# Normalised graph convolution with residual, then top-2 mixture-of-experts feed-forward

A Trainium2 kernel in raw Bass, and a series of changes to it. Each change is traced through the code, then its result is given.

The kernel handles tokens in `NG` groups of four 128-row tiles: it normalises them, multiplies by the scaled adjacency and the graph weights, adds the residual, and stores `h1` to `out`. Each group is then normalised again, routed to its top two of eight experts, split into high and low fp16 parts, and scattered into `routed` by Pool. Expert tiles of 256 rows are loaded back, turned, passed through the SiLU-gated feed-forward and added into `out`; two of them run in every `tiles` step of the group loop and the rest in `tiles_after`. PE, ACT, DVE, Pool and SP each run their own program, and counting semaphores order them. PSUM banks 0 to 3 serve both the graph products and the expert tiles, bank 4 the router, bank 6 the transposes of expert rows.

## The inputs

The reference program's inputs, by name, type and shape:

~~~text
x: float32 [64, 128, 256]
adj: float32 [128, 128]
L0_gnn_weight: float32 [256, 256]
L0_gnn_bias: float32 [256]
L0_ffn_Wg: float32 [256, 8]
L0_ffn_bg: float32 [8]
L0_ffn_W1: float32 [8, 256, 512]
L0_ffn_W3: float32 [8, 256, 512]
L0_ffn_W2: float32 [8, 512, 256]
~~~

## The kernel

This version passes the check below. Parts that the changes do not touch are left out, as marked.

~~~python
from contextlib import ExitStack
import concourse.bass as bass
from concourse import mybir
ALU = mybir.AluOpType
ACT = mybir.ActivationFunctionType
F32 = mybir.dt.float32
F16 = mybir.dt.float16
BF16 = mybir.dt.bfloat16
I32 = mybir.dt.int32
U32 = mybir.dt.uint32
AX_X = mybir.AxisListType.X
MAX_OVER_PARTITIONS = bass.bass_isa.ReduceOp.max
P = 128
EPS = 1e-5
class Steps:
    def __init__(self, engine, semaphore):
        self.engine, self.semaphore, self.at, self.done = engine, semaphore, 0, 0
    def mark(self, instruction):
        instruction.then_inc(self.semaphore, 1)
        self.done += 1
    def wait(self):
        self.engine.wait_ge(self.semaphore, self.at + self.done)
    def link(self, instruction):
        self.mark(instruction)
        self.wait()
    def restart(self, at):
        self.at, self.done = at, 0
def build(nc, x, adj, gnn_w, gnn_b, wg, bg, w1, w3, w2, out):
    B, N, D = x.shape
    E, _, HID = w1.shape
    T = B * N
    TOP = 2
    assert N == P and D == 2 * P and HID == 4 * P and T % (4 * P) == 0
    KC = D // P
    HC = HID // P
    G = 4
    NG = T // (G * P)
    TILE = 2 * P
    NT = T * TOP // TILE + E - 1
    NTP = NT + 1
    REGION = T + TILE
    ROW = D + 8
    TOKEN, MARGIN, FIRST = D, D + 1, D + 2
    PIECE = KC * HID
    SLOT = 3 * PIECE
    PER_GROUP = G * P * TOP // TILE
    LEAD = 7
    ROUTED = LEAD - 1
    EARLY = ROUTED * PER_GROUP - (E - 1)
    PER_STEP = 2
    SQUARES, CUTS = 4, 4
    PAIR = 2
    FIRST_CUT = SQUARES
    assert HC * D == PIECE and PAIR * SQUARES == E and PAIR * CUTS == E and FIRST_CUT + CUTS == LEAD + 1
    INTERLEAVED = PER_STEP * (NG - 2 - LEAD)
    assert (NG - LEAD) % 2 == 1 and INTERLEAVED < EARLY and (NT - EARLY) % 2 == 0
    X_SCALE = 2.0 ** 11
    DVE_LINKS = {"cut": 36, "tiles": 36}
    ROUTER = 4
    DOWN = (5, 7)
    TURN = 6
    SUM = 7
    tokens_in = x.rearrange("b n d -> (b n) d")
    routed = nc.dram_tensor("routed", (E * REGION + TILE, ROW), F32).ap()
    with ExitStack() as ctx:
        def sb(name, shape, dt):
            return ctx.enter_context(nc.sbuf_tensor(name, shape, dt))
        def sem(name):
            return ctx.enter_context(nc.semaphore(name))
        bank = [ctx.enter_context(nc.psum_tensor(f"bank{i}", [P, 512], F32)) for i in range(8)]
# ... lines 71 to 228 left out
        y_ready = sem("y_ready")
        def phase1_steps(engine, step, between, steps=None):
            def pairs(n0, n1, kind):
                base = steps.at + steps.done if steps is not None else 0
                with engine.Fori(0, (n1 - n0) // 2) as i:
                    for k in range(2):
                        if steps is not None:
                            steps.restart(i * (2 * DVE_LINKS[kind]) + (base + k * DVE_LINKS[kind]))
                        step(i * 2 + (n0 + k), (n0 + k) % 2, kind)
                        assert steps is None or steps.done == DVE_LINKS[kind], (kind, steps.done)
                if steps is not None:
                    steps.restart(base + (n1 - n0) * DVE_LINKS[kind])
            for n in range(SQUARES):
                step(n, n % 2, "squares")
            step(SQUARES, SQUARES % 2, "scales")
            pairs(FIRST_CUT + 1, LEAD, "cut")
            step(LEAD, LEAD % 2, "cut")
            between()
            step(LEAD + 1, (LEAD + 1) % 2, "tiles")
            step(LEAD + 2, (LEAD + 2) % 2, "tiles")
            pairs(LEAD + 3, NG - 2, "tiles")
            step(NG - 2, (NG - 2) % 2, "tiles")
            step(NG - 1, (NG - 1) % 2, "last")
            step(NG, NG % 2, "end")
        def early(n, par, k):
            return (n - (LEAD + 1)) * PER_STEP + k, ((par - (LEAD + 1)) * PER_STEP + k) % 2
        def tiles_after(engine, tile, after_first, late=lambda: None):
            for i in range(INTERLEAVED, EARLY):
                tile(i, i % 2)
# ... lines 258 to 265 left out
        def is_first(n, k=1):
            return isinstance(n, int) and n < k
        block = ctx.enter_context(nc.Block())
        @block.sync
        def _(sp):
# ... lines 271 to 288 left out
            def load_tile(i, par):
# ... lines 290 to 293 left out
                sp.dma_start(xr[:, par, :, :],
                             routed[bass.ds(at, TILE), :].rearrange("(c p) w -> p c w", p=P)
                             ).then_inc(rows_loaded[par], 16)
            def step(n, par, kind):
                if kind == "squares":
                    load_weights(n)
                if kind != "end":
                    sp.wait_ge(h1_done, (n + 1) * G)
                    sp.dma_start(out[bass.ds(n * (G * P), G * P), :].rearrange("(t p) d -> p t d", p=P),
                                 h1[:, par, :, :]).then_inc(h1_stored[par], 16)
                    if not (isinstance(n, int) and n + 2 >= NG):
                        sp.dma_start(xg[:, par, :, :], tokens_in[bass.ds((n + 2) * (G * P), G * P), :].rearrange(
                            "(t p) d -> p t d", p=P)).then_inc(x_loaded[par], 16)
                if kind == "tiles":
                    for k in range(PER_STEP):
                        i, tile_par = early(n, par, k)
                        load_tile(i + 2, tile_par)
            def first_tiles():
                sp.wait_ge(tiles_ready, 1)
                for par in range(2):
                    sp.wait_ge(scattered[par], 16 * TOP * G * ((ROUTED + 1 - par) // 2))
                load_tile(0, 0)
                load_tile(1, 1)
# ... lines 317 to 333 left out
        def _(pool):
# ... lines 335 to 357 left out
            nc.gpsimd.iota(pad_rows[:, :, TOKEN].bitcast(I32), pattern=[[P, 2]], base=T,
                           channel_multiplier=1).then_inc(consts_ready, 1)
            pool.wait_ge(consts_ready, 1)
            pool.dma_start(routed[E * REGION:E * REGION + TILE, :].rearrange("(c p) w -> p c w", p=P),
                           pad_rows[:, :, :]).then_inc(blank_stored, 16)
            pool.dma_start(out[T:T + TILE, :].rearrange("(c p) d -> p c d", p=P),
                           pad_rows[:, :, 0:D]).then_inc(dump_stored, 16)
            def low_parts(n, par):
                for t in range(G):
                    pool.wait_ge(high_ready, n * G + t + 1)
                    nc.gpsimd.tensor_tensor(rows16[:, par, t, D:2 * D], xn2[:, par, t, :], rows16[:, par, t, 0:D],
                                            ALU.subtract).then_inc(low_ready, 1)
            def scatter(n, par):
                pool.wait_ge(low_ready, (n + 1) * G)
                pool.wait_ge(places_ready, n + 1)
                pool.sem_inc(pool_passed)
                for t in range(G):
                    for k in range(TOP):
                        pool.indirect_dma_start(
                            routed, bass.IndirectOffsetOnAxis(ap=slot_index[:, par, k, t:t + 1], axis=0),
                            rows[:, par, t, :], None).then_inc(scattered[par], 16)
            def add(i, par):
                pool.wait_ge(y_ready, i + 1)
                if not is_first(i):
                    pool.wait_ge(y_added, i * 32)
                pool.sem_inc(pool_passed)
                for c in range(2):
                    pool.indirect_dma_start(
                        out, bass.IndirectOffsetOnAxis(ap=target[:, par, c:c + 1], axis=0),
                        y[:, par, c, :], None, compute_op=ALU.add).then_inc(y_added, 16)
            def step(n, par, kind):
                if kind == "tiles":
                    low_parts(n - 1, 1 - par)
                    if is_first(n, LEAD + 2):
                        scatter(n - 2, par)
                    else:
                        i, tile_par = early(n, par, 0)
                        add(i - 1, 1 - tile_par)
                    add(*early(n, par, 0))
                    scatter(n - 1, 1 - par)
                    return
                if kind == "last":
                    low_parts(n - 1, 1 - par)
                    scatter(n - 1, 1 - par)
                    return
                if kind == "end":
                    low_parts(n - 1, 1 - par)
                    add(INTERLEAVED - 1, (INTERLEAVED - 1) % 2)
                    scatter(n - 1, 1 - par)
                    return
                if not is_first(n):
                    low_parts(n - 1, 1 - par)
                if not is_first(n, 2):
                    scatter(n - 2, par)
            def stored(groups):
                pool.wait_ge(dump_stored, 16)
                for par in range(2):
                    pool.wait_ge(h1_stored[par], 16 * groups // 2)
            phase1_steps(pool, step, lambda: stored(ROUTED))
            tiles_after(pool, add, lambda: None, lambda: stored(NG))
            pool.wait_ge(y_added, NT * 32)
        @block.scalar
        def _(act):
            act.wait_ge(degree_sum, 1)
            nc.scalar.activation(degree[:, 2:3], degree[:, 1:2], ACT.Sqrt).then_inc(degree_root, 1)
            def root(n, which, ready, done):
                act.wait_ge(ready, n + 1)
                nc.scalar.activation(std[:, which, :], mean_var[:, which, :, 1], ACT.Sqrt).then_inc(done, 1)
            def normalise1(n, par, tiles=range(G)):
                act.wait_ge(norm1_ready, n + 1)
                for t in tiles:
                    nc.scalar.activation(xn[:, par, t, :], xg[:, par, t, :], ACT.Identity,
                                         bias=shift[:, 0, t:t + 1], scale=inv_std[:, 0, t:t + 1]
                                         ).then_inc(xn_ready, 1)
            def turn_x(i, par):
                act.wait_ge(x_turned, i + 1)
                nc.scalar.copy(xt[:, par, :, :, :].rearrange("p a c s -> p (a c s)"),
                               bank[TURN][:, :].bitcast(F16)).then_inc(xt_ready, 1)
            def tile(i, par, turn_next=True, between=lambda hc: None):
                def high(hc):
                    act.wait_ge(hid_ready, i * HC + hc + 1)
                    nc.scalar.copy(hh[:, par, 0, hc, :], hid[:, hc, :]).then_inc(hid_high, 1)
                if not is_first(i, 2):
                    act.wait_ge(down_ready, i - 1)
                for hc in range(HC):
                    act.wait_ge(up_ready, i * HC + hc + 1)
                    if not (is_first(i) and hc < 2):
                        act.wait_ge(hid_ready, i * HC + hc - 1)
                    nc.scalar.activation(silu[:, hc % 2, :], bank[hc][:, 0:TILE], ACT.Silu,
                                         scale=silu_scale[:, 0:1]).then_inc(silu_ready, 1)
                    if hc >= 1:
                        high(hc - 1)
                    between(hc)
                high(HC - 1)
                if turn_next and not (isinstance(i, int) and i == NT - 1):
                    turn_x(i + 1, 1 - par)
                act.wait_ge(margin_ready, i + 1)
                nc.scalar.activation(tanh[:, par, :], margin[:, par, :], ACT.Tanh, scale=0.5).then_inc(tanh_ready, 1)
            def take_z(n, t):
                act.wait_ge(z_ready, n * G + t + 1)
                if not (is_first(n) and t < 2):
                    act.wait_ge(gnn_ready, n * G + t - 1)
                nc.scalar.copy(zt[:, t % 2, :], bank[t % 2][:, 0:D]).then_inc(zt_ready, 1)
            def take_xn2(n, t):
                act.wait_ge(turned2, n * G + t + 1)
                if not (is_first(n) and t < 2):
                    act.wait_ge(logits_ready, n * G + t - 1)
                nc.scalar.copy(xn2t[:, t % 2, :], bank[t % 2][:, 0:D]).then_inc(xn2t_ready, 1)
            def normalise2(n, par, tiles=range(G)):
                act.wait_ge(norm2_ready, n + 1)
                if not is_first(n, 2):
                    act.wait_ge(low_ready, (n - 1) * G)
                for t in tiles:
                    nc.scalar.activation(xn2[:, par, t, :], h1[:, par, t, :], ACT.Identity,
                                         bias=shift[:, 1, t:t + 1], scale=inv_std[:, 1, t:t + 1]
                                         ).then_inc(xn2_ready, 1)
            def high_parts(n, par, tiles=range(G)):
                if not is_first(n, 2):
                    act.wait_ge(scattered[par], (n - par) * (8 * TOP * G))
                for t in tiles:
                    act.wait_ge(xn2_ready, n * G + t + 1)
                    nc.scalar.copy(rows16[:, par, t, 0:D], xn2[:, par, t, :]).then_inc(high_ready, 1)
# ... lines 480 to 487 left out
            def cut_weights(n, pieces):
                for piece in pieces:
                    e, j = (n - FIRST_CUT) * PAIR + piece // 3, piece % 3
                    act.wait_ge(w_low, e * 3 + (j + 1))
                    nc.scalar.activation(halves[:, bass.ds(e * (2 * SLOT) + j * 2 * PIECE, PIECE)],
                                         weights[:, bass.ds((e + 1) * SLOT + j * PIECE, PIECE)],
                                         ACT.Identity, scale=w_scale[:, 0:1]).then_inc(w_high, 1)
            root(0, 0, stats1_ready, std1_ready)
            act.wait_ge(x_loaded[0], 16)
            normalise1(0, 0)
            def lead_step(n, par, kind):
                def cut(*pieces):
                    if kind in ("scales", "cut"):
                        cut_weights(n, pieces)
                def square(*pieces):
                    if kind == "squares":
                        square_weights(n, pieces)
                take_z(n, 0)
                take_z(n, 1)
                root(n + 1, 0, stats1_ready, std1_ready)
                if not is_first(n):
                    high_parts(n - 1, 1 - par, range(0, 2))
                take_z(n, 2)
                if kind == "cut":
                    cut(0)
                take_z(n, 3)
                if not is_first(n):
                    high_parts(n - 1, 1 - par, range(2, G))
                if kind == "cut":
                    cut(1)
                square((0, 0))
                normalise1(n + 1, 1 - par)
                if not is_first(n):
                    take_xn2(n - 1, 0)
                    take_xn2(n - 1, 1)
                root(n, 1, stats2_ready, std2_ready)
                if kind == "scales":
                    act.wait_ge(norm_ready, 1)
                    nc.scalar.activation(norm[:, 2:3], norm[:, 1:2], ACT.Sqrt).then_inc(root_ready, 1)
                square((0, 1))
                if not is_first(n):
                    take_xn2(n - 1, 2)
                    take_xn2(n - 1, 3)
                if kind == "scales":
                    cut(0, 1)
                cut(2, 3)
                normalise2(n, par)
                square((1, 0), (1, 1))
                cut(4, 5)
            def step(n, par, kind):
                if kind == "last":
                    take_z(n, 0)
                    take_z(n, 1)
                    root(n - 1, 1, stats2_ready, std2_ready)
                    take_z(n, 2)
                    take_z(n, 3)
                    normalise2(n - 1, 1 - par)
                    take_xn2(n - 1, 0)
                    take_xn2(n - 1, 1)
                    root(n, 1, stats2_ready, std2_ready)
                    take_xn2(n - 1, 2)
                    take_xn2(n - 1, 3)
                    normalise2(n, par)
                    high_parts(n - 1, 1 - par)
                elif kind == "end":
                    take_xn2(n - 1, 0)
                    take_xn2(n - 1, 1)
                    turn_x(INTERLEAVED, INTERLEAVED % 2)
                    take_xn2(n - 1, 2)
                    take_xn2(n - 1, 3)
                    high_parts(n - 1, 1 - par)
                elif kind == "tiles":
                    def fill(hc):
                        if not is_first(n, LEAD + 2):
                            normalise2(n - 1, 1 - par, [hc])
                    take_z(n, 0)
                    take_z(n, 1)
                    if not is_first(n, LEAD + 2):
                        root(n - 1, 1, stats2_ready, std2_ready)
                    take_z(n, 2)
                    take_z(n, 3)
                    root(n + 1, 0, stats1_ready, std1_ready)
                    turn_x(*early(n, par, 0))
                    tile(*early(n, par, 0), False, fill)
                    take_xn2(n - 1, 0)
                    take_xn2(n - 1, 1)
                    turn_x(*early(n, par, 1))
                    take_xn2(n - 1, 2)
                    take_xn2(n - 1, 3)
                    high_parts(n - 1, 1 - par)
                    tile(*early(n, par, 1), False, lambda hc: normalise1(n + 1, 1 - par, [hc]))
                else:
                    lead_step(n, par, kind)
            phase1_steps(act, step, lambda: None)
            tiles_after(act, tile, lambda: None)
        @block.vector
        def _(dve):
            steps = Steps(dve, dve_step)
            link, mark = steps.link, steps.mark
            dve.wait_ge(adj_loaded, 16)
            link(nc.vector.tensor_reduce(degree[:, 0:1], adj_sb[:, :], AX_X, ALU.add))
            nc.vector.tensor_scalar(degree[:, 1:2], degree[:, 0:1], 2.0 ** -126, None, ALU.max).then_inc(degree_sum, 1)
            mark(nc.vector.tensor_scalar(degree[:, 0:1], degree[:, 0:1], 0.0, None, ALU.is_gt))
            dve.wait_ge(degree_root, 1)
            link(nc.vector.reciprocal(degree[:, 3:4], degree[:, 2:3]))
            link(nc.vector.tensor_tensor(degree[:, 1:2], degree[:, 3:4], degree[:, 0:1], ALU.mult))
            nc.vector.tensor_scalar(adj_sb[:, :], adj_sb[:, :], degree[:, 1:2], None, ALU.mult
                                    ).then_inc(adj_half, 1)
            dve.wait_ge(gnn_loaded, 32)
            for j in range(2):
                link(nc.vector.tensor_copy(bias_cut[:, j, :], bias_row[:, j, :]))
                link(nc.vector.tensor_tensor(bias_row[:, j + 1, :], bias_row[:, j, :], bias_cut[:, j, :],
                                             ALU.subtract))
            nc.vector.tensor_copy(bias_cut[:, 2, :], bias_row[:, 2, :]).then_inc(bias_cut_ready, 1)
            dve.wait_ge(router_loaded, 32)
            nc.vector.tensor_scalar(wg_scaled[:, :, :], wg_sb[:, :, :], 1.0 / X_SCALE, None, ALU.mult)
            dve.wait_ge(adj_turned, 1)
            nc.vector.tensor_scalar(adj_t[:, :], bank[TURN][:, 0:P], degree[:, 1:2], None, ALU.mult
# ... lines 606 to 612 left out
            def statistics1(n, par):
                dve.wait_ge(x_loaded[par], ((n - par) * 8) + 16)
                for t in range(G):
                    mark(nc.vector.bn_stats(stats[:, 0, t, :], xg[:, par, t, :]))
                steps.wait()
                dve.sem_inc(dve_passed)
                stats_of(xg, 0, stats1_ready)
            def inverse(n, which, std_ready, ready, scale):
                dve.wait_ge(std_ready, n + 1)
                link(nc.vector.reciprocal(inv_std[:, which, :], std[:, which, :]))
                if scale != 1.0:
                    link(nc.vector.tensor_scalar(inv_std[:, which, :], inv_std[:, which, :], scale, None, ALU.mult))
                nc.vector.scalar_tensor_tensor(shift[:, which, :], mean_var[:, which, :, 0], -1.0,
                                               inv_std[:, which, :], ALU.mult, ALU.mult).then_inc(ready, 1)
            def residual(n, par, tiles=range(G)):
                if not is_first(n, 2):
                    dve.wait_ge(h1_stored[par], (n - par) * 8)
                for t in tiles:
                    dve.wait_ge(gnn_ready, n * G + t + 1)
                    nc.vector.tensor_tensor(h1[:, par, t, :], bank[2 + t % 2][:, 0:D], xg[:, par, t, :], ALU.add
                                            ).then_inc(h1_done, 1)
                    if t >= 1:
                        dve.wait_ge(h1_done, n * G + t)
                        mark(nc.vector.bn_stats(stats[:, 1, t - 1, :], h1[:, par, t - 1, :]))
                if G - 1 not in tiles:
                    return
                dve.wait_ge(h1_done, n * G + G)
                mark(nc.vector.bn_stats(stats[:, 1, G - 1, :], h1[:, par, G - 1, :]))
                steps.wait()
                dve.sem_inc(dve_passed)
                stats_of(h1, 1, stats2_ready)
            def route(n, par):
                dve.wait_ge(logits_ready, (n + 1) * G)
                nc.vector.tensor_tensor(
                    logits[:, :, :], bank[ROUTER][:, 0:G * E].rearrange("p (t e) -> p t e", t=G),
                    bg_sb[:, :].unsqueeze(1).to_broadcast([P, G, E]), ALU.add).then_inc(logits_taken, 1)
                dve.wait_ge(logits_taken, n + 1)
                dve.sem_inc(dve_passed)
                for t in range(G):
                    mark(nc.vector.max(top8[:, t, :], logits[:, t, :]))
                steps.wait()
                dve.sem_inc(dve_passed)
                for t in range(G):
                    mark(nc.vector.max_index(top_index[:, t, :], top8[:, t, :], logits[:, t, :]))
                steps.wait()
                for k in range(TOP):
                    mark(nc.vector.tensor_tensor(onehot[:, k, :, :],
                                                 expert_no[:, :].unsqueeze(1).to_broadcast([P, G, E]),
                                                 top_index[:, :, k].unsqueeze(2).to_broadcast([P, G, E]),
                                                 ALU.is_equal))
                steps.wait()
                if not is_first(n, 2):
                    dve.wait_ge(scattered[par], (n - par) * (8 * TOP * G))
                nc.vector.tensor_tensor(picks[:, :, :], onehot[:, 0, :, :], onehot[:, 1, :, :], ALU.add
                                        ).then_inc(picks_ready, 1)
                nc.vector.tensor_tensor(rows[:, par, :, MARGIN], top8[:, :, 0], top8[:, :, 1], ALU.subtract)
                nc.vector.tensor_copy(rows[:, par, :, FIRST], top_index[:, :, 0])
                mark(nc.vector.tensor_copy(rows[:, par, :, TOKEN].bitcast(I32), token[:, :]))
                dve.wait_ge(picks_ready, n + 1)
                link(nc.vector.tensor_reduce(picks_sum[:, :], picks[:, :, :].rearrange("p t e -> p e t"),
                                             AX_X, ALU.add))
                mark(nc.vector.tensor_scalar(token[:, :], token[:, :], G * P, None, ALU.add))
                if not is_first(n):
                    dve.wait_ge(running_ready, n)
                nc.vector.tensor_tensor(running[:, 1 - par, :], running[:, par, :], picks_sum[:, :], ALU.add
                                        ).then_inc(running_ready, 1)
            def places(n, par):
                dve.wait_ge(before_ready, n + 1)
                link(nc.vector.tensor_tensor(place[:, :, :], bank[ROUTER][:, 0:G * E].rearrange("p (t e) -> p t e", t=G),
                                             region_of[:, :].unsqueeze(1).to_broadcast([P, G, E]), ALU.add))
                for k in range(TOP):
                    mark(nc.vector.tensor_tensor(place_of[:, k, :, :], onehot[:, k, :, :], place[:, :, :], ALU.mult))
                steps.wait()
                link(nc.vector.tensor_reduce(slot_of[:, :, :], place_of[:, :, :, :], AX_X, ALU.add))
                nc.vector.tensor_copy(slot_index[:, par, :, :], slot_of[:, :, :]).then_inc(places_ready, 1)
# ... lines 688 to 756 left out
            def read_meta(i, par):
# ... lines 758 to 764 left out
                nc.vector.scalar_tensor_tensor(margin[:, par, :], own[:, par, :], 1.0, xr[:, par, :, MARGIN],
                                               ALU.subtract, ALU.mult).then_inc(margin_ready, 1)
            def tile(i, par, turn_next=True):
                def low(hc):
                    dve.wait_ge(hid_high, i * HC + hc + 1)
                    nc.vector.tensor_tensor(hh[:, par, 1, hc, :], hid[:, hc, :], hh[:, par, 0, hc, :],
                                            ALU.subtract).then_inc(hid_low, 1)
                for hc in range(HC):
                    dve.wait_ge(silu_ready, i * HC + hc + 1)
                    if not is_first(i):
                        dve.wait_ge(hid_low, (i - 1) * HC + hc + 1)
                    nc.vector.scalar_tensor_tensor(hid[:, hc, :], bank[hc][:, TILE:2 * TILE], up_scale[:, 0:1],
                                                   silu[:, hc % 2, :], ALU.mult, ALU.mult).then_inc(hid_ready, 1)
                    if hc >= 1:
                        low(hc - 1)
                low(HC - 1)
                read_meta(i, par)
                if not is_first(i):
                    scale_y(i - 1, 1 - par)
                dve.wait_ge(tanh_ready, i + 1)
                nc.vector.tensor_scalar(gate[:, par, :], tanh[:, par, :], 1.0, y_scale[:, 0:1], ALU.add, ALU.mult
                                        ).then_inc(gate_ready, 1)
# ... lines 787 to 794 left out
            statistics1(0, 0)
            inverse(0, 0, std1_ready, norm1_ready, 1.0)
            def lead_step(n, par, kind):
                def low(*pieces):
                    if kind in ("scales", "cut"):
                        low_weights(n, pieces)
                def square(k):
                    if kind != "squares":
                        return
                    dve.wait_ge(w_loaded[n], 48 * PAIR)
                    if n >= 1:
                        dve.wait_ge(squares_summed, n)
                    piece = weights[:, (n * PAIR + k + 2) * SLOT - PIECE:(n * PAIR + k + 2) * SLOT]
                    nc.vector.tensor_tensor(squares[:, k, SLOT - PIECE:SLOT], piece, piece, ALU.mult
                                            ).then_inc(squares_dve, 1)
                statistics1(n + 1, 1 - par)
                if not is_first(n, 2):
                    route(n - 2, par)
                inverse(n + 1, 0, std1_ready, norm1_ready, 1.0)
                residual(n, par, range(0, 2))
                if not is_first(n, 2):
                    places(n - 2, par)
                if kind == "cut":
                    low(0)
                square(0)
                if kind == "scales":
                    dve.wait_ge(squares_summed, SQUARES)
                    nc.vector.tensor_reduce(norm[:, 0:1], bank[SUM][:, :], AX_X, ALU.max).then_inc(sum_taken, 1)
                    dve.wait_ge(sum_taken, 1)
                    nc.vector.tensor_scalar(norm[:, 1:2], norm[:, 0:1], 1.05, 2.0 ** -60, ALU.mult, ALU.max
                                            ).then_inc(norm_ready, 1)
                residual(n, par, range(2, G))
                inverse(n, 1, std2_ready, norm2_ready, X_SCALE)
                square(1)
                if kind == "scales":
                    scales()
                    low(0)
                low(1, 2, 3, 4, 5)
            def step(n, par, kind):
                if kind == "last":
                    inverse(n - 1, 1, std2_ready, norm2_ready, X_SCALE)
                    residual(n, par)
                    inverse(n, 1, std2_ready, norm2_ready, X_SCALE)
                    route(n - 1, 1 - par)
                    places(n - 1, 1 - par)
                elif kind == "end":
                    route(n - 1, 1 - par)
                elif kind == "tiles":
                    residual(n, par, range(0, 2))
                    if not is_first(n, LEAD + 2):
                        inverse(n - 1, 1, std2_ready, norm2_ready, X_SCALE)
                    statistics1(n + 1, 1 - par)
                    if is_first(n, LEAD + 2):
                        places(n - 2, par)
                    residual(n, par, range(2, G))
                    inverse(n + 1, 0, std1_ready, norm1_ready, 1.0)
                    tile(*early(n, par, 0))
                    route(n - 1, 1 - par)
                    tile(*early(n, par, 1))
                    places(n - 1, 1 - par)
                else:
                    lead_step(n, par, kind)
            def table_and_route():
                early_table()
                route(LEAD - 1, (LEAD - 1) % 2)
            def places_and_table():
                places(NG - 1, (NG - 1) % 2)
                late_table()
            phase1_steps(dve, step, table_and_route, steps)
            tiles_after(dve, tile, places_and_table)
            scale_y(NT - 1, (NT - 1) % 2)
        @block.tensor
        def _(pe):
            pe.wait_ge(consts_ready, 1)
            pe.wait_ge(adj_half, 1)
            nc.tensor.transpose(bank[TURN][:, 0:P], adj_sb[:, :], ident32[:, :]).then_inc(adj_turned, 1)
            pe.wait_ge(setup_ready, 1)
            pe.wait_ge(bias_moved, 48)
            def z(n, par, t):
                pe.wait_ge(xn_ready, n * G + t + 1)
                for c in range(KC):
                    mm = nc.tensor.matmul(bank[t % 2][:, c * P:(c + 1) * P], xn[:, par, t, c * P:(c + 1) * P],
                                          adj_t[:, :], start=True, stop=True)
                mm.then_inc(z_ready, 1)
            def gnn(n, t):
                pe.wait_ge(zt_ready, n * G + t + 1)
                if not (is_first(n) and t < 2):
                    pe.wait_ge(h1_done, n * G + t - 1)
                o = bank[2 + t % 2][:, 0:D]
                nc.tensor.matmul(o, ones[0:3, :], bias3[:, :], start=True, stop=False)
                for c in range(KC):
                    mm = nc.tensor.matmul(o, zt[:, t % 2, c * P:(c + 1) * P], gw_sb[:, c, :],
                                          start=False, stop=(c == KC - 1))
                mm.then_inc(gnn_ready, 1)
            def turn2(n, par, t):
                pe.wait_ge(xn2_ready, n * G + t + 1)
                for c in range(KC):
                    mm = nc.tensor.transpose(bank[t % 2][:, c * P:(c + 1) * P],
                                             xn2[:, par, t, c * P:(c + 1) * P], ident32[:, :])
                mm.then_inc(turned2, 1)
            def router(n, t):
                pe.wait_ge(xn2t_ready, n * G + t + 1)
                if t == 0 and not is_first(n):
                    pe.wait_ge(places_ready, n)
                for c in range(KC):
                    mm = nc.tensor.matmul(bank[ROUTER][:, t * E:(t + 1) * E], xn2t[:, t % 2, c * P:(c + 1) * P],
                                          wg_scaled[:, c, :], start=(c == 0), stop=(c == KC - 1))
                mm.then_inc(logits_ready, 1)
            def picks_before(n, par):
                pe.wait_ge(picks_ready, n + 1)
                o = bank[ROUTER]
                nc.tensor.matmul(o[:, 0:G * E], before[:, :], picks[:, :, :].rearrange("p t e -> p (t e)"),
                                 start=True, stop=False)
                for t in range(G - 1):
                    nc.tensor.matmul(o[:, (t + 1) * E:G * E], ones[:, :],
                                     picks[:, t, :].unsqueeze(1).to_broadcast([P, G - 1 - t, E]),
                                     start=False, stop=False)
                nc.tensor.matmul(o[:, 0:G * E], ones[:, :], running[:, par, :].unsqueeze(1).to_broadcast([P, G, E]),
                                 start=False, stop=True).then_inc(before_ready, 1)
            def sum_squares(n):
                for k in range(PAIR):
# ... lines 916 to 922 left out
            def counts(groups, in_bank):
                pe.wait_ge(running_ready, groups)
                pe.wait_ge(places_ready, groups)
                nc.tensor.matmul(bank[in_bank][:, 0:E], ones[:, :], running[:, groups % 2, :], start=True, stop=True
                                 ).then_inc(counts_ready, 1)
            def turn_x(i, par):
                pe.wait_ge(rows_loaded[par], (i - par) * 8 + 16)
                if not is_first(i):
                    pe.wait_ge(xt_ready, i)
                o = bank[TURN][:, :].bitcast(F16)
                for c in range(2):
                    for part in range(2):
                        for k in range(KC):
                            at = (part * KC + k) * TILE + c * P
                            mm = nc.tensor.transpose(o[:, at:at + P],
                                                     xr16[:, par, c, part * D + k * P:part * D + (k + 1) * P],
                                                     ident16[:, :])
                mm.then_inc(x_turned, 1)
            def down(i, par):
                w = pe.value_load(tile_weights[0:1, bass.ds(i, 1)], min_val=0, max_val=(E - 1) * 2 * SLOT)
                pe.wait_ge(hid_low, (i + 1) * HC)
                if not is_first(i, 2):
                    pe.wait_ge(y_ready, i - 1)
                for c in range(2):
                    terms = [(hc, a, b) for hc in range(HC) for a, b in ((0, 0), (0, 1), (1, 0))]
                    for j, (hc, a, b) in enumerate(terms):
                        mm = nc.tensor.matmul(bank[DOWN[par]][:, c * D:(c + 1) * D],
# ... lines 950 to 952 left out
                mm.then_inc(down_ready, 1)
            def tile(i, par, turn_next=True, h1_taken=None):
                w = pe.value_load(tile_weights[0:1, bass.ds(i, 1)], min_val=0, max_val=(E - 1) * 2 * SLOT)
                pe.wait_ge(xt_ready, i + 1)
                for hc in range(HC):
                    if not is_first(i):
                        pe.wait_ge(hid_ready, (i - 1) * HC + hc + 1)
                    if hc == 2 and h1_taken is not None:
                        pe.wait_ge(h1_done, h1_taken)
                    for side in range(2):
                        terms = [(k, a, b) for k in range(KC) for a, b in ((0, 0), (0, 1), (1, 0))]
                        for j, (k, a, b) in enumerate(terms):
                            mm = nc.tensor.matmul(
                                bank[hc][:, side * TILE:(side + 1) * TILE],
                                halves[:, bass.ds(w + ((2 * side + a) * PIECE + k * HID + hc * P), P)],
                                xt[:, par, b, k, :], start=(j == 0), stop=(j == len(terms) - 1))
                    mm.then_inc(up_ready, 1)
                if turn_next and not (isinstance(i, int) and i == NT - 1):
                    turn_x(i + 1, 1 - par)
                if not is_first(i):
                    down(i - 1, 1 - par)
            def finish(n, par, before_router=lambda: None):
                turn2(n, par, 0)
                turn2(n, par, 1)
                before_router()
                router(n, 0)
                for t in range(1, G):
                    if t + 1 < G:
                        turn2(n, par, t + 1)
                    router(n, t)
            def banks_free(i):
                pe.wait_ge(hid_ready, (i + 1) * HC)
            def gnn_products(n, par, before_gnn=lambda t: None):
                z(n, par, 0)
                for t in range(G):
                    if t + 1 < G:
                        z(n, par, t + 1)
                    before_gnn(t)
                    gnn(n, t)
            def step(n, par, kind):
                if kind == "end":
                    finish(n - 1, 1 - par, lambda: turn_x(INTERLEAVED, INTERLEAVED % 2))
                elif kind == "last":
                    gnn_products(n, par, lambda t: banks_free(INTERLEAVED - 1) if t == 0 else None)
                    finish(n - 1, 1 - par)
                    picks_before(n - 1, 1 - par)
                elif kind == "tiles":
                    def before_gnn(t):
                        if t == 0 and not is_first(n, LEAD + 2):
                            banks_free(early(n, par, 0)[0] - 1)
                        if t == 2 and is_first(n, LEAD + 2):
                            picks_before(n - 2, par)
                        if t == 3:
                            turn_x(*early(n, par, 0))
                    gnn_products(n, par, before_gnn)
                    if is_first(n, LEAD + 2):
                        pe.wait_ge(tiles_ready, 1)
                        pe.wait_ge(w_low, 3 * E + 3)
                    i, tile_par = early(n, par, 0)
                    tile(i, tile_par, False, (n + 1) * G)
                    pe.wait_ge(hid_ready, i * HC + 2)
                    finish(n - 1, 1 - par, lambda: turn_x(*early(n, par, 1)))
                    i, tile_par = early(n, par, 1)
                    tile(i, tile_par, False)
                    picks_before(n - 1, 1 - par)
                    pe.wait_ge(hid_ready, i * HC + 2)
                else:
                    def before_gnn(t):
                        if t != 2:
                            return
                        if not is_first(n, 2):
                            picks_before(n - 2, par)
                        if kind == "scales":
                            sum_squares(n - 1)
                    gnn_products(n, par, before_gnn)
                    if kind == "squares" and n >= 1:
                        sum_squares(n - 1)
                    if not is_first(n):
                        finish(n - 1, 1 - par)
            def last_counts():
                picks_before(NG - 1, (NG - 1) % 2)
                counts(NG, ROUTER)
            phase1_steps(pe, step, lambda: counts(ROUTED, SUM))
            tiles_after(pe, tile, last_counts, lambda: pe.wait_ge(tiles_ready, 2))
            down(NT - 1, (NT - 1) % 2)
_INS = ["x", "adj", "L0_gnn_weight", "L0_gnn_bias", "L0_ffn_Wg", "L0_ffn_bg", "L0_ffn_W1", "L0_ffn_W3", "L0_ffn_W2"]
PAD_ROWS = 2 * P
def kernel(**inputs):
# ... lines 1041 to 1043 left out
    from concourse.bass_utils import run_bass_kernel_spmd as _run
    nc = _bacc.Bacc("TRN2", target_bir_lowering=False, num_devices=1)
    arrays, args = {}, []
    for name in _INS:
        a = _np.ascontiguousarray(inputs[name])
        arrays[f"in_{name}_dram"] = a
        args.append(nc.dram_tensor(f"in_{name}_dram", a.shape, _mybir.dt.from_np(a.dtype), kind="ExternalInput").ap())
    b, n, d = inputs["x"].shape
    out = nc.dram_tensor("out_0_dram", (b * n + PAD_ROWS, d), F32, kind="ExternalOutput").ap()
# ... lines 1053 to 1056 left out
~~~

## The check

Each version is built for the chip and then run in the instruction-level simulator with its race detector on. The run must end, and the outputs must be finite and agree with the reference within bounds. A version can fail by a data race (a PSUM bank conflict among them), a semaphore race, a deadlock, NaN or inf, wrong values, a read of memory that it has not written, or a refusal by the build. The simulator fills memory that was never written with NaN and refuses most reads of bytes that still belong to an earlier tile.

## Change 1, to the kernel above

~~~diff
--- before.py
+++ after.py
@@ -413,7 +413,7 @@
                 pool.wait_ge(dump_stored, 16)
                 for par in range(2):
                     pool.wait_ge(h1_stored[par], 16 * groups // 2)
-            phase1_steps(pool, step, lambda: stored(ROUTED))
+            phase1_steps(pool, step, lambda: stored(LEAD))
             tiles_after(pool, add, lambda: None, lambda: stored(NG))
             pool.wait_ge(y_added, NT * 32)
         @block.scalar
@@ -536,19 +536,13 @@
                 cut(4, 5)
             def step(n, par, kind):
                 if kind == "last":
-                    take_z(n, 0)
-                    take_z(n, 1)
-                    root(n - 1, 1, stats2_ready, std2_ready)
-                    take_z(n, 2)
-                    take_z(n, 3)
-                    normalise2(n - 1, 1 - par)
-                    take_xn2(n - 1, 0)
-                    take_xn2(n - 1, 1)
+                    high_parts(n - 1, 1 - par)
+                    for t in range(G):
+                        take_xn2(n - 1, t)
+                    for t in range(G):
+                        take_z(n, t)
                     root(n, 1, stats2_ready, std2_ready)
-                    take_xn2(n - 1, 2)
-                    take_xn2(n - 1, 3)
                     normalise2(n, par)
-                    high_parts(n - 1, 1 - par)
                 elif kind == "end":
                     take_xn2(n - 1, 0)
                     take_xn2(n - 1, 1)
@@ -557,25 +551,21 @@
                     take_xn2(n - 1, 3)
                     high_parts(n - 1, 1 - par)
                 elif kind == "tiles":
-                    def fill(hc):
-                        if not is_first(n, LEAD + 2):
-                            normalise2(n - 1, 1 - par, [hc])
-                    take_z(n, 0)
-                    take_z(n, 1)
-                    if not is_first(n, LEAD + 2):
-                        root(n - 1, 1, stats2_ready, std2_ready)
-                    take_z(n, 2)
-                    take_z(n, 3)
+                    def first_fill(hc):
+                        normalise1(n + 1, 1 - par, [hc])
+                        high_parts(n - 1, 1 - par, [hc])
+                    for t in range(G):
+                        take_z(n, t)
+                    turn_x(*early(n, par, 0))
                     root(n + 1, 0, stats1_ready, std1_ready)
-                    turn_x(*early(n, par, 0))
-                    tile(*early(n, par, 0), False, fill)
+                    root(n, 1, stats2_ready, std2_ready)
+                    tile(*early(n, par, 0), False, first_fill)
                     take_xn2(n - 1, 0)
                     take_xn2(n - 1, 1)
                     turn_x(*early(n, par, 1))
                     take_xn2(n - 1, 2)
                     take_xn2(n - 1, 3)
-                    high_parts(n - 1, 1 - par)
-                    tile(*early(n, par, 1), False, lambda hc: normalise1(n + 1, 1 - par, [hc]))
+                    tile(*early(n, par, 1), False, lambda hc: normalise2(n, par, [hc]))
                 else:
                     lead_step(n, par, kind)
             phase1_steps(act, step, lambda: None)
@@ -832,22 +822,21 @@
                 low(1, 2, 3, 4, 5)
             def step(n, par, kind):
                 if kind == "last":
-                    inverse(n - 1, 1, std2_ready, norm2_ready, X_SCALE)
-                    residual(n, par)
+                    route(n - 1, 1 - par)
+                    residual(n, par, range(0, 2))
+                    places(n - 1, 1 - par)
+                    residual(n, par, range(2, G))
                     inverse(n, 1, std2_ready, norm2_ready, X_SCALE)
-                    route(n - 1, 1 - par)
-                    places(n - 1, 1 - par)
                 elif kind == "end":
                     route(n - 1, 1 - par)
                 elif kind == "tiles":
                     residual(n, par, range(0, 2))
-                    if not is_first(n, LEAD + 2):
-                        inverse(n - 1, 1, std2_ready, norm2_ready, X_SCALE)
                     statistics1(n + 1, 1 - par)
                     if is_first(n, LEAD + 2):
                         places(n - 2, par)
                     residual(n, par, range(2, G))
                     inverse(n + 1, 0, std1_ready, norm1_ready, 1.0)
+                    inverse(n, 1, std2_ready, norm2_ready, X_SCALE)
                     tile(*early(n, par, 0))
                     route(n - 1, 1 - par)
                     tile(*early(n, par, 1))
@@ -980,8 +969,6 @@
                     if t + 1 < G:
                         turn2(n, par, t + 1)
                     router(n, t)
-            def banks_free(i):
-                pe.wait_ge(hid_ready, (i + 1) * HC)
             def gnn_products(n, par, before_gnn=lambda t: None):
                 z(n, par, 0)
                 for t in range(G):
@@ -993,29 +980,26 @@
                 if kind == "end":
                     finish(n - 1, 1 - par, lambda: turn_x(INTERLEAVED, INTERLEAVED % 2))
                 elif kind == "last":
-                    gnn_products(n, par, lambda t: banks_free(INTERLEAVED - 1) if t == 0 else None)
                     finish(n - 1, 1 - par)
-                    picks_before(n - 1, 1 - par)
+                    gnn_products(n, par, lambda t: picks_before(n - 1, 1 - par) if t == 2 else None)
                 elif kind == "tiles":
                     def before_gnn(t):
-                        if t == 0 and not is_first(n, LEAD + 2):
-                            banks_free(early(n, par, 0)[0] - 1)
                         if t == 2 and is_first(n, LEAD + 2):
                             picks_before(n - 2, par)
                         if t == 3:
                             turn_x(*early(n, par, 0))
                     gnn_products(n, par, before_gnn)
+                    i, tile_par = early(n, par, 0)
                     if is_first(n, LEAD + 2):
                         pe.wait_ge(tiles_ready, 1)
                         pe.wait_ge(w_low, 3 * E + 3)
-                    i, tile_par = early(n, par, 0)
                     tile(i, tile_par, False, (n + 1) * G)
-                    pe.wait_ge(hid_ready, i * HC + 2)
+                    pe.wait_ge(hid_ready, (i + 1) * HC)
                     finish(n - 1, 1 - par, lambda: turn_x(*early(n, par, 1)))
                     i, tile_par = early(n, par, 1)
                     tile(i, tile_par, False)
                     picks_before(n - 1, 1 - par)
-                    pe.wait_ge(hid_ready, i * HC + 2)
+                    pe.wait_ge(hid_ready, (i + 1) * HC)
                 else:
                     def before_gnn(t):
                         if t != 2:
~~~

The change reorders the `tiles` and `last` steps on the scalar, vector and tensor engines, drops `banks_free`, and turns Pool's wait `stored(ROUTED)` into `stored(LEAD)`. Two things are to be checked: whether PE writes banks 0 to 3 only after the previous tile's readers have finished, and whether the count that `stored(LEAD)` awaits on each `h1_stored[par]` is reached only by complete stores of the groups meant.

`z` and `turn2` write banks 0 and 1, and `gnn` writes banks 2 and 3. After each `tile` of a `tiles` step PE awaits `hid_ready` at `(i + 1) * HC`. DVE raises it with the read of `bank[hc][:, TILE:2 * TILE]`, behind `silu_ready`, which ACT raises on reading the other half. All four banks are read by then, so this place holds.

SP adds 16 per store, and `stored(LEAD)` awaits `16 * 7 // 2` = 56 on both semaphores. Groups 0, 2, 4 make 48 on the even one and group 6 makes 64; groups 1, 3, 5 and then 7 do the same on the odd one. By the Trainium skill's DMA page the count climbs engine by engine, and an increment lands only after that engine's earlier writes.

Before Pool's `scatter(5)`, DVE has passed `statistics1(8)`, whose load SP queued behind the store of group 6 on the same 16 engines, so `h1_stored[0]` is complete. Nothing Pool awaits follows the store of group 7. The wait on `h1_stored[1]` can pass eight increments into that store: a semaphore race.

Verdict: it fails with a semaphore race.

Result: the version failed with a semaphore race.

~~~text
SemaphoreRace: Pool (I-850) waits for semaphore $111 h1_stored1 >= 56, which can be met part-way through SP (I-116) (incremented it to 64): on hardware the wait may pass before all of it has landed.
~~~

## Change 2, to the kernel above

~~~diff
--- before.py
+++ after.py
@@ -536,19 +536,13 @@
                 cut(4, 5)
             def step(n, par, kind):
                 if kind == "last":
-                    take_z(n, 0)
-                    take_z(n, 1)
-                    root(n - 1, 1, stats2_ready, std2_ready)
-                    take_z(n, 2)
-                    take_z(n, 3)
-                    normalise2(n - 1, 1 - par)
-                    take_xn2(n - 1, 0)
-                    take_xn2(n - 1, 1)
+                    high_parts(n - 1, 1 - par)
+                    for t in range(G):
+                        take_xn2(n - 1, t)
+                    for t in range(G):
+                        take_z(n, t)
                     root(n, 1, stats2_ready, std2_ready)
-                    take_xn2(n - 1, 2)
-                    take_xn2(n - 1, 3)
                     normalise2(n, par)
-                    high_parts(n - 1, 1 - par)
                 elif kind == "end":
                     take_xn2(n - 1, 0)
                     take_xn2(n - 1, 1)
@@ -557,25 +551,21 @@
                     take_xn2(n - 1, 3)
                     high_parts(n - 1, 1 - par)
                 elif kind == "tiles":
-                    def fill(hc):
-                        if not is_first(n, LEAD + 2):
-                            normalise2(n - 1, 1 - par, [hc])
-                    take_z(n, 0)
-                    take_z(n, 1)
-                    if not is_first(n, LEAD + 2):
-                        root(n - 1, 1, stats2_ready, std2_ready)
-                    take_z(n, 2)
-                    take_z(n, 3)
+                    def first_fill(hc):
+                        normalise1(n + 1, 1 - par, [hc])
+                        high_parts(n - 1, 1 - par, [hc])
+                    for t in range(G):
+                        take_z(n, t)
+                    turn_x(*early(n, par, 0))
                     root(n + 1, 0, stats1_ready, std1_ready)
-                    turn_x(*early(n, par, 0))
-                    tile(*early(n, par, 0), False, fill)
+                    root(n, 1, stats2_ready, std2_ready)
+                    tile(*early(n, par, 0), False, first_fill)
                     take_xn2(n - 1, 0)
                     take_xn2(n - 1, 1)
                     turn_x(*early(n, par, 1))
                     take_xn2(n - 1, 2)
                     take_xn2(n - 1, 3)
-                    high_parts(n - 1, 1 - par)
-                    tile(*early(n, par, 1), False, lambda hc: normalise1(n + 1, 1 - par, [hc]))
+                    tile(*early(n, par, 1), False, lambda hc: normalise2(n, par, [hc]))
                 else:
                     lead_step(n, par, kind)
             phase1_steps(act, step, lambda: None)
@@ -832,22 +822,21 @@
                 low(1, 2, 3, 4, 5)
             def step(n, par, kind):
                 if kind == "last":
-                    inverse(n - 1, 1, std2_ready, norm2_ready, X_SCALE)
-                    residual(n, par)
+                    route(n - 1, 1 - par)
+                    residual(n, par, range(0, 2))
+                    places(n - 1, 1 - par)
+                    residual(n, par, range(2, G))
                     inverse(n, 1, std2_ready, norm2_ready, X_SCALE)
-                    route(n - 1, 1 - par)
-                    places(n - 1, 1 - par)
                 elif kind == "end":
                     route(n - 1, 1 - par)
                 elif kind == "tiles":
                     residual(n, par, range(0, 2))
-                    if not is_first(n, LEAD + 2):
-                        inverse(n - 1, 1, std2_ready, norm2_ready, X_SCALE)
                     statistics1(n + 1, 1 - par)
                     if is_first(n, LEAD + 2):
                         places(n - 2, par)
                     residual(n, par, range(2, G))
                     inverse(n + 1, 0, std1_ready, norm1_ready, 1.0)
+                    inverse(n, 1, std2_ready, norm2_ready, X_SCALE)
                     tile(*early(n, par, 0))
                     route(n - 1, 1 - par)
                     tile(*early(n, par, 1))
@@ -980,8 +969,6 @@
                     if t + 1 < G:
                         turn2(n, par, t + 1)
                     router(n, t)
-            def banks_free(i):
-                pe.wait_ge(hid_ready, (i + 1) * HC)
             def gnn_products(n, par, before_gnn=lambda t: None):
                 z(n, par, 0)
                 for t in range(G):
@@ -993,29 +980,26 @@
                 if kind == "end":
                     finish(n - 1, 1 - par, lambda: turn_x(INTERLEAVED, INTERLEAVED % 2))
                 elif kind == "last":
-                    gnn_products(n, par, lambda t: banks_free(INTERLEAVED - 1) if t == 0 else None)
                     finish(n - 1, 1 - par)
-                    picks_before(n - 1, 1 - par)
+                    gnn_products(n, par, lambda t: picks_before(n - 1, 1 - par) if t == 2 else None)
                 elif kind == "tiles":
                     def before_gnn(t):
-                        if t == 0 and not is_first(n, LEAD + 2):
-                            banks_free(early(n, par, 0)[0] - 1)
                         if t == 2 and is_first(n, LEAD + 2):
                             picks_before(n - 2, par)
                         if t == 3:
                             turn_x(*early(n, par, 0))
                     gnn_products(n, par, before_gnn)
+                    i, tile_par = early(n, par, 0)
                     if is_first(n, LEAD + 2):
                         pe.wait_ge(tiles_ready, 1)
                         pe.wait_ge(w_low, 3 * E + 3)
-                    i, tile_par = early(n, par, 0)
                     tile(i, tile_par, False, (n + 1) * G)
-                    pe.wait_ge(hid_ready, i * HC + 2)
+                    pe.wait_ge(hid_ready, (i + 1) * HC)
                     finish(n - 1, 1 - par, lambda: turn_x(*early(n, par, 1)))
                     i, tile_par = early(n, par, 1)
                     tile(i, tile_par, False)
                     picks_before(n - 1, 1 - par)
-                    pe.wait_ge(hid_ready, i * HC + 2)
+                    pe.wait_ge(hid_ready, (i + 1) * HC)
                 else:
                     def before_gnn(t):
                         if t != 2:
~~~

The change runs `normalise2` of a group inside its own `tiles` step, moves `normalise1` and `high_parts` into the first tile, reorders `last`, and replaces `banks_free` by higher counts in the waits after each tile. Two things are to be checked: whether every bank that `z`, `gnn` and `finish` write has been read by its earlier users, and whether the new orders on ACT, DVE and PE contain no circular wait.

In a `tiles` step PE awaits `hid_ready` at `(i + 1) * HC` after each `tile`. DVE raises it on reading `bank[hc]`, behind ACT's `silu_ready`, so banks 0 to 3 are free for `turn2`, `z` and `gnn`. In the other direction `gnn` awaits `zt_ready` and `router` awaits `xn2t_ready`, so ACT has copied banks 0 and 1. `pe.wait_ge(h1_done, h1_taken)` with `(n + 1) * G` frees banks 2 and 3.

In a `tiles` step ACT's two `root` calls need `statistics1(n + 1)` and `residual(n, ...)`, which precede DVE's two `inverse` calls; both come before either engine's first `tile`. `high_parts(n - 1, ...)` and `finish(n - 1, ...)` use `xn2` from the preceding step. `normalise2(n, ...)` awaits `low_ready` at `(n - 1) * G`, which Pool reaches in step n - 1.

In `last`, `finish(n - 1, ...)` feeds `route`, `route` feeds `picks_before` at t = 2, and that feeds `places`. `gnn` at t = 2 and 3 awaits residuals 0 and 1 of this group, which DVE issues ahead of `places`. No wait points back.

Verdict: it passes the check.

Result: the version passed the check.

## Change 3, on top of change 2

~~~diff
--- before.py
+++ after.py
@@ -993,13 +993,14 @@
                     if is_first(n, LEAD + 2):
                         pe.wait_ge(tiles_ready, 1)
                         pe.wait_ge(w_low, 3 * E + 3)
+                    i, tile_par = early(n, par, 0)
                     tile(i, tile_par, False, (n + 1) * G)
-                    pe.wait_ge(hid_ready, (i + 1) * HC)
+                    pe.wait_ge(hid_ready, i * HC + 2)
                     finish(n - 1, 1 - par, lambda: turn_x(*early(n, par, 1)))
                     i, tile_par = early(n, par, 1)
                     tile(i, tile_par, False)
                     picks_before(n - 1, 1 - par)
-                    pe.wait_ge(hid_ready, (i + 1) * HC)
+                    pe.wait_ge(hid_ready, i * HC + 2)
                 else:
                     def before_gnn(t):
                         if t != 2:
~~~

The change lowers PE's two waits on `hid_ready` in the `tiles` step from `(i + 1) * HC` to `i * HC + 2` and repeats the assignment of `i, tile_par`. Two things are to be checked: whether `finish` and `z` write only banks whose readers the lower count covers, and whether `gnn` writes `bank[2]` and `bank[3]` only after the preceding tile's reads of them.

`finish` writes banks 0 and 1 in `turn2`, bank 4 in `router` and bank 6 in `turn_x`; `z` writes banks 0 and 1. DVE raises `hid_ready` once per `hc` with the instruction that reads `bank[hc]`, and awaits `silu_ready` for ACT's read of the same bank. `i * HC + 2` therefore covers both readers of banks 0 and 1. The second `tile` has its own wait per bank, `(i - 1) * HC + hc + 1`, and the repeated assignment yields the same pair.

`gnn` writes `bank[2 + t % 2]`, which the lower count leaves out. `gnn(n, 0)` awaits `zt_ready` at n * G + 1, raised by `take_z(n, 0)`. ACT issues that after its whole preceding `tile`, whose `high(HC - 1)` awaits `hid_ready` at `(i + 1) * HC`.

The Trainium skill's PSUM page calls ACT's queue strict FIFO, so `zt_ready` comes after ACT's and DVE's reads of banks 2 and 3. In `last`, `take_z` also follows the second `tile` of step NG - 2, so `gnn` is ordered there too.

Verdict: it passes the check.

Result: the version passed the check.

## Change 4, on top of change 2

~~~diff
--- before.py
+++ after.py
@@ -536,13 +536,19 @@
                 cut(4, 5)
             def step(n, par, kind):
                 if kind == "last":
+                    take_z(n, 0)
+                    take_z(n, 1)
+                    root(n - 1, 1, stats2_ready, std2_ready)
+                    take_z(n, 2)
+                    take_z(n, 3)
+                    normalise2(n - 1, 1 - par)
+                    take_xn2(n - 1, 0)
+                    take_xn2(n - 1, 1)
+                    root(n, 1, stats2_ready, std2_ready)
+                    take_xn2(n - 1, 2)
+                    take_xn2(n - 1, 3)
+                    normalise2(n, par)
                     high_parts(n - 1, 1 - par)
-                    for t in range(G):
-                        take_xn2(n - 1, t)
-                    for t in range(G):
-                        take_z(n, t)
-                    root(n, 1, stats2_ready, std2_ready)
-                    normalise2(n, par)
                 elif kind == "end":
                     take_xn2(n - 1, 0)
                     take_xn2(n - 1, 1)
@@ -822,11 +828,11 @@
                 low(1, 2, 3, 4, 5)
             def step(n, par, kind):
                 if kind == "last":
+                    inverse(n - 1, 1, std2_ready, norm2_ready, X_SCALE)
+                    residual(n, par)
+                    inverse(n, 1, std2_ready, norm2_ready, X_SCALE)
                     route(n - 1, 1 - par)
-                    residual(n, par, range(0, 2))
                     places(n - 1, 1 - par)
-                    residual(n, par, range(2, G))
-                    inverse(n, 1, std2_ready, norm2_ready, X_SCALE)
                 elif kind == "end":
                     route(n - 1, 1 - par)
                 elif kind == "tiles":
@@ -969,6 +975,8 @@
                     if t + 1 < G:
                         turn2(n, par, t + 1)
                     router(n, t)
+            def banks_free(i):
+                pe.wait_ge(hid_ready, (i + 1) * HC)
             def gnn_products(n, par, before_gnn=lambda t: None):
                 z(n, par, 0)
                 for t in range(G):
@@ -980,10 +988,13 @@
                 if kind == "end":
                     finish(n - 1, 1 - par, lambda: turn_x(INTERLEAVED, INTERLEAVED % 2))
                 elif kind == "last":
+                    gnn_products(n, par, lambda t: banks_free(INTERLEAVED - 1) if t == 0 else None)
                     finish(n - 1, 1 - par)
-                    gnn_products(n, par, lambda t: picks_before(n - 1, 1 - par) if t == 2 else None)
+                    picks_before(n - 1, 1 - par)
                 elif kind == "tiles":
                     def before_gnn(t):
+                        if t == 0 and not is_first(n, LEAD + 2):
+                            banks_free(early(n, par, 0)[0] - 1)
                         if t == 2 and is_first(n, LEAD + 2):
                             picks_before(n - 2, par)
                         if t == 3:
~~~

The change puts back the former `last` step on ACT, DVE and PE and the `banks_free` waits, and keeps the newer scalar and vector order of the `tiles` step. Two things are to be checked: whether every `banks_free` wait names a tile already issued, and whether `root`, `inverse` and `normalise2` run once per group, so that `std2_ready`, `norm2_ready` and `xn2_ready` count groups correctly.

`banks_free(early(n, par, 0)[0] - 1)` runs from n = `LEAD + 2` and names the second tile of the preceding step, which PE has issued and awaited. In `last`, `INTERLEAVED - 1` = 2 * (NG - 9) - 1 is the second tile of step NG - 2. These waits hold.

The kept `tiles` step runs `root(n, 1, ...)`, `inverse(n, 1, ...)` and `normalise2(n, ...)` for its own group, so step NG - 2 already brings `std2_ready` to NG - 1. `last`, with n = NG - 1, calls `root(n - 1, 1, ...)` again, and ACT writes `std[:, 1, :]` a second time. DVE opens `last` with `inverse(n - 1, 1, ...)`, which awaits `std2_ready` at NG - 1. The earlier root has met that, so the reciprocal reads `std[:, 1, :]` unordered against ACT's second write: a data race.

A second fault lies further on in DVE's program. The extra root lifts `std2_ready` to NG, so `inverse(n, 1, ...)` can pass before the root of group NG - 1 and take the old deviation.

Verdict: it fails with a data race.

Result: the version failed with a data race.

~~~text
RaceCondition: Single-core race (core 0)
READ(std) without proper synchronization with prior op WRITE(std) which is Activation instruction #512, but this READ is only synchronized with Activation instructions through #509.
Prior Instruction I-2506 : ACT Activation wait:S[stats2_ready]>=15 out=[dt.float32@std_set+4:[[8, 128], [1, 4]]] in=[dt.float32@mean_var_set+9:[[16, 128], [2, 4]], 0, 1, 0] func=ActivationFunctionType.Sqrt  update:S[std2_ready]++1
Current Instruction I-4572 : DVE Reciprocal wait:S[std2_ready]>=15 out=[dt.float32@inv_std_set+4:[[8, 128], [1, 4]]] in=[dt.float32@std_set+4:[[8, 128], [1, 4]]]  update:S[dve_step]++1
~~~
